# A change to a kernel

A Trainium2 kernel in raw Bass. Each change is traced through the code before it is run; then its result is given, and at the end why.

## The inputs

From the reference program:

~~~python
kernel_name = 'mk_gnn_preln_d4_gnn_r32_1f10a5'
~~~

The reference program's inputs, by name, type and shape:

~~~text
x: float32 [3125, 32]
src: int32 [53125]
dst: int32 [53125]
edge_attr_16: float32 [53125, 16]
edge_type_20: int32 [53125]
L0_gnn_V1: float32 [8, 32, 32]
L0_gnn_a1: float32 [20, 8]
L0_gnn_loop1: float32 [32, 32]
L0_gnn_b1: float32 [32]
L0_gnn_V2: float32 [8, 32, 32]
L0_gnn_a2: float32 [20, 8]
L0_gnn_loop2: float32 [32, 32]
L0_gnn_b2: float32 [32]
L2_gnn_W1f: float32 [80, 64]
L2_gnn_b1f: float32 [64]
L2_gnn_W2f: float32 [64, 32]
L2_gnn_b2f: float32 [32]
L2_gnn_W1b: float32 [80, 64]
L2_gnn_b1b: float32 [64]
L2_gnn_W2b: float32 [64, 32]
L2_gnn_b2b: float32 [32]
L2_gnn_W1n: float32 [64, 64]
L2_gnn_b1n: float32 [64]
L2_gnn_W2n: float32 [64, 32]
L2_gnn_b2n: float32 [32]
L3_gnn_Wq: float32 [32, 32]
L3_gnn_Wk: float32 [32, 32]
L3_gnn_Wv: float32 [32, 32]
L3_gnn_Wo: float32 [32, 32]
~~~

## The kernel

This version passes the check below. Parts that the changes do not touch are left out, as marked.

~~~python
from contextlib import ExitStack
import concourse.bass as bass
from concourse import mybir
ALU = mybir.AluOpType
ACT = mybir.ActivationFunctionType
F32 = mybir.dt.float32
BF16 = mybir.dt.bfloat16
F16 = mybir.dt.float16
I32 = mybir.dt.int32
U32 = mybir.dt.uint32
AX_X = mybir.AxisListType.X
P = 128
N = 3125
E = 53125
R = 20
NBASIS = 8
F = 32
FE = 16
HID = 64
HEADS, DH = 4, 8
LN_EPS = 1e-5
# ... lines 22 to 37 stand in the diff
BANK = 512
class Steps:
    def __init__(self, eng, sem, base=0):
        self.eng, self.sem, self.base, self.count = eng, sem, base, 0
    def done(self, instruction):
        instruction.then_inc(self.sem, 1)
        self.count += 1
        self.eng.wait_ge(self.sem, self.base + self.count)
# ... lines 46 to 65 left out
def build(nc, a, out):
    ctx = ExitStack()
    def sb(stack, name, shape, dt=F32):
        return stack.enter_context(nc.sbuf_tensor(name, shape, dt))
# ... lines 70 to 72 left out
    def sem(stack, name):
        taken.append(stack.enter_context(nc.semaphore(name)))
        return taken[-1]
    def clear_semaphores():
        with nc.Block() as block:
            @block.gpsimd
            def _(pool):
                numbers = sorted(x.num for x in taken)
# ... lines 81 to 83 left out
                        pool.sem_clear(range(first, n + 1))
                        first = following
# ... lines 86 to 92 stand in the diff
            "src_rows": nc.dram_tensor("source_rows", (T, P), F16, kind="Internal").ap(),
            "kv": nc.dram_tensor("kv_table", (NP_, 2 * F), F32, kind="Internal").ap(),
# ... lines 95 to 98 left out
            "iota": sb(ctx, "iota", [P, P]),
# ... lines 100 to 108 left out
            "dcol": sb(ctx, "dst_columns", [1, 2, T], I32),
# ... lines 110 to 117 left out
        with ExitStack() as with_records:
# ... lines 119 to 124 left out
            with ExitStack() as st:
                front, parts = flow_front(nc, a, s, sb, sem, st)
                sum_layer(nc, a, s, d, sb, ps, sem, parts)
                flow_layer(nc, a, s, d, sb, ps, sem, front)
# ... lines 129 to 134 left out
def sort_edges(nc, a, s, d, sb, ps, sem):
    with ExitStack() as st:
        stage = sb(st, "stage", [EP, EC, REC])
        dst = sb(st, "dst_in", [EP, EC], I32)
        src = sb(st, "src_in", [EP, EC], I32)
# ... lines 140 to 145 stand in the diff
            rank = sb(st2, "rank", [EP, NB, EC])
            blk = sb(st2, "block_of_dst", [EP, EC])
            tmp = sb(st2, "int_scratch", [EP, EC], I32)
            tmp2 = sb(st2, "int_scratch2", [EP, EC], I32)
            below = sb(st2, "strictly_below", [P, P])
            run = sb(st2, "running_counts", [EP, NB + 1])
            cnt = sb(st2, "block_counts", [EP, NB])
            tot = sb(st2, "total_counts", [EP, NB])
            toti = sb(st2, "total_counts_int", [EP, NB], I32)
            tiles = sb(st2, "block_tiles", [EP, NB])
# ... lines 156 to 161 stand in the diff
            pcol = ps(st2, "p_column", [P, BANK])
            pdb = ps(st2, "p_block_of_tile", [P, BANK])
            loaded = sem(st2, "dst_loaded")
            staged = sem(st2, "edges_loaded")
            consts = sem(st2, "consts")
# ... lines 167 to 169 left out
            tmap = sem(st2, "tile_map_ready")
            recs = sem(st2, "records_zeroed")
# ... lines 172 to 187 stand in the diff
                    pool.memset(s["ident"][:], 0.0).then_inc(consts, 1)
                    pool.memset(s["identb"][:], 0.0).then_inc(consts, 1)
                    pool.memset(s["ones"][:], 1.0).then_inc(consts, 1)
                    pool.memset(below[:], 0.0).then_inc(consts, 1)
                    pool.iota(s["iota"][:], pattern=[[1, P]], base=0, channel_multiplier=0,
                              allow_small_or_imprecise_dtypes=True).then_inc(consts, 1)
                    pool.iota(s["iotab"][:], pattern=[[1, P]], base=0, channel_multiplier=0,
# ... lines 195 to 201 stand in the diff
                    pool.affine_select(out=below[:], in_=below[:], compare_op=ALU.is_ge, fill=1.0, base=0,
                                       pattern=[[-1, P]], channel_multiplier=1).then_inc(consts, 1)
                    pool.memset(s["rec"][:], 0.0).then_inc(recs, 1)
                    pool.wait_ge(recs, 1)
                    pool.memset(s["rec"][:, :, DSTL:DSTL + 1], -1.0).then_inc(recs, 1)
# ... lines 207 to 219 stand in the diff
                        last = dve.tensor_scalar(mask[:, b, :], blk[:], float(b), None, ALU.is_equal)
                    v.done(last)
                    m2 = mask[:].rearrange("p b c -> p (b c)")
                    v.done(dve.tensor_tensor_scan(rank[:].rearrange("p b c -> p (b c)"), m2, m2, 0.0,
                                                  ALU.add, ALU.max))
                    v.done(dve.memset(run[:, 0:1], 0.0))
                    v.done(dve.tensor_copy(run[:, 1:NB + 1], rank[:, :, EC - 1]))
                    dve.tensor_tensor(cnt[:], run[:, 1:NB + 1], run[:, 0:NB], ALU.subtract)\
# ... lines 228 to 233 stand in the diff
                    v.done(dve.tensor_copy(toti[:], tot[:]))
                    v.done(dve.tensor_scalar(toti[:], toti[:], 7, None, ALU.arith_shift_right))
                    v.done(dve.tensor_copy(tiles[:], toti[:]))
                    v.done(dve.tensor_tensor_scan(upto[:], tiles[:], tiles[:], 0.0, ALU.add, ALU.max))
                    v.done(dve.tensor_tensor(off[:], upto[:], tiles[:], ALU.subtract))
                    v.done(dve.scalar_tensor_tensor(out=off[:], in0=off[:], scalar=float(P),
# ... lines 240 to 243 left out
                    for b in range(NB):
                        last = dve.scalar_tensor_tensor(out=rank[:, b, :], in0=rank[:, b, :],
                                                        scalar=off[:, b:b + 1], in1=mask[:, b, :],
                                                        op0=ALU.add, op1=ALU.mult)
                    v.done(last)
                    v.done(dve.tensor_reduce(blk[:], rank[:].rearrange("p b c -> p c b"), AX_X, ALU.add))
                    v.done(dve.tensor_copy(tmp[:], blk[:]))
                    v.done(dve.tensor_scalar(tmp2[:], tmp[:], P - 1, None, ALU.bitwise_and))
# ... lines 252 to 260 stand in the diff
                    dve.tensor_scalar(s["any_tile"][:], tiles[0:1, :], 1.0, None, ALU.min)
                    v.done(dve.tensor_scalar(tot[0:1, :], upto[0:1, :], -1.0, 0.0, ALU.add, ALU.max))
                    dve.tensor_scalar(s["last_tile"][:], tot[0:1, :], float(OW), None, ALU.mult)
                    dve.tensor_scalar(s["dcol"][:, 0, :], dblk, float(F), None, ALU.mult)
# ... lines 265 to 271 stand in the diff
                              skip_group_check=True).then_inc(counts_ready, 1)
                    pe.wait_ge(cols, 1)
                    pe.matmul(pcol[0:NB, 0:1], upto[0:1, :], s["ones"][0:1, 0:1], start=True, stop=True)\
                        .then_inc(cols, 1)
                    pe.wait_ge(tmap, 1)
# ... lines 277 to 335 stand in the diff
                @block.sync
                def _(sp):
                    front["sp"](sp)
    with ExitStack() as st:
        f = sb(st, "index_scratch", [P, T])
        back = sem(st, "records_back")
        vs = sem(st, "index_steps")
        with nc.Block() as block:
# ... lines 344 to 350 stand in the diff
                dve.wait_ge(back, 16)
                v.done(dve.tensor_copy(s["dstl"][:], s["rec"][:, :, DSTL]))
                v.done(dve.tensor_copy(s["idx_src"][:], s["rec"][:, :, SRC]))
                v.done(dve.tensor_scalar(f[:], s["rec"][:, :, SRC], float(R), None, ALU.mult))
                v.done(dve.tensor_tensor(s["idx_msg"][:], f[:], s["rec"][:, :, TYPE], ALU.add))
def norm_vector(dve, s, v, ln_var, ln_std):
# ... lines 357 to 364 left out
    dve.tensor_scalar(stat[:, 1, :], stat[:, 0, :], 1.0 / F, LN_EPS, ALU.mult, ALU.add).then_inc(ln_var, 1)
    dve.wait_ge(ln_std, 1)
    v.done(dve.reciprocal(stat[:, 3, :], stat[:, 2, :]))
    v.done(dve.scalar_tensor_tensor(out=h3, in0=c3, scalar=0.0, in1=bc(3), op0=ALU.max, op1=ALU.mult))
# ... lines 369 to 380 left out
def copy_transposed(eng, copy, s, pt, turned, taken):
    for c in range((NB + 3) // 4):
        n = min(4 * P, NP_ - 4 * P * c)
        eng.wait_ge(turned, c + 1)
        copy(s["hT"][0:F, 4 * P * c:4 * P * c + n], pt[c % 2][0:F, 0:n]).then_inc(taken, 1)
TURNS = (NB + 3) // 4
def relation_weights(a, sb, sem, st, layer):
    V = sb(st, f"basis{layer}", [F, NBASIS, F])
    coef = sb(st, f"coef{layer}", [F, R * NBASIS])
    W = sb(st, f"w_rel{layer}", [F, R, F])
    Wt = sb(st, f"w_rel_term{layer}", [F, R, F])
    w_in, wstep, w_ready = (sem(st, f"{n}{layer}") for n in ("w_in", "wsteps", "w_ready"))
    def load(sp):
        sp.dma_start(V[:], a[f"L0_gnn_V{layer}"].rearrange("b i o -> i b o")).then_inc(w_in, 16)
        sp.dma_start(coef[:], a[f"L0_gnn_a{layer}"].rearrange("(z r) b -> z (r b)", z=1)
                     .to_broadcast([F, R * NBASIS])).then_inc(w_in, 16)
    def make(eng):
# ... lines 398 to 407 left out
        eng.sem_inc(w_ready, 1)
    return W, load, make, w_ready
def table_stage(nc, a, s, d, sb, ps, sem, st, layer, W, w_ready):
# ... lines 411 to 413 left out
    py = [[ps(st, f"p_message{layer}{i}{j}", [P, BANK]) for j in range(2)] for i in range(2)]
# ... lines 415 to 430 left out
    def dve_part(dve, beside=lambda b: None):
# ... lines 432 to 437 left out
        dve.sem_inc(h_ready, 1)
# ... lines 439 to 445 left out
    def act_part(act, beside=lambda b: None):
        if layer == 1:
            norm_scalar(act, s, ln_var, ln_std)
        for b in range(NB):
# ... lines 450 to 452 left out
            act.copy(y[b % 2][:, half:2 * half], py[b % 2][1][:, 0:half]).then_inc(got[1], 1)
# ... lines 454 to 468 left out
RG, RPT, RBUFS = 11, 3, 4
RGT = RG - RPT
RGROUPS = T // RG
# ... lines 472 to 475 left out
def edge_rows(s, d, sb, sem, st, pt):
    srcf = sb(st, "source_centred", [P, T])
    typf = sb(st, "type_float", [P, T])
    turned = [sb(st, f"{n}_turned", [P, CHUNKS, P], F16) for n in ("src", "type")]
    ready, done, copied, out = (sem(st, f"edge_rows_{n}") for n in ("ready", "done", "copied", "out"))
    def dve_part(dve):
        dve.tensor_scalar(srcf[:], s["rec"][:, :, SRC], float(-MIDDLE), None, ALU.add).then_inc(ready, 1)
        dve.tensor_copy(typf[:], s["rec"][:, :, TYPE]).then_inc(ready, 1)
# ... lines 484 to 506 left out
def add_up_pass(nc, a, s, d, sb, ps, sem, k, init, finish):
    name = f"rel{k}"
    with ExitStack() as st:
        acc = ps(st, f"{name}_acc", [P, 2 * BANK])
        parts = init(st, acc)
        with ExitStack() as st1:
            rows = [sb(st1, f"{name}_rows{b}", [P, RGT, F]) for b in range(RBUFS)]
            hot = [sb(st1, f"{name}_onehot{b}", [P, RG, P]) for b in range(RBUFS)]
            srcs = [sb(st1, f"{name}_sources{b}", [P, RW], F16) for b in range(RBUFS)]
            typs = [sb(st1, f"{name}_types{b}", [R, RW], F16) for b in range(RBUFS)]
            which = [sb(st1, f"{name}_source_onehot{b}", [P, NB, RW], BF16) for b in range(2)]
# ... lines 518 to 526 stand in the diff
            pz = ps(st1, f"p_{name}_terms", [P, 2 * BANK])
            pc = ps(st1, f"p_{name}_coef", [P, BANK])
            gathered = s["moved"][name]
            edge_in = [sem(st1, f"{name}_edge_rows_in{b}") for b in range(RBUFS)]
            (rows_used, hot_ready, which_ready, kinds_ready, pick_done, pick_taken, coef_done, coef_taken, z_done, z_taken,
             msg_ready, used, basis_in, parts_ready, steps) = (
                sem(st1, f"{name}_{n}") for n in
# ... lines 534 to 536 left out
            edges = edge_rows(s, d, sb, sem, st1, pz) if k == 1 else None
            with nc.Block() as block:
                @block.gpsimd
                def _(pool):
                    if k == 1:
                        pool.iota(s["node"][:], pattern=[[P, NB]], base=-MIDDLE, channel_multiplier=1,
                                  allow_small_or_imprecise_dtypes=True).then_inc(parts_ready, 1)
                        pool.iota(s["lane"][:], pattern=[[1, 1]], base=0, channel_multiplier=1,
                                  allow_small_or_imprecise_dtypes=True).then_inc(parts_ready, 1)
                    for g in range(RGROUPS):
                        b = g % RBUFS
                        if g >= RBUFS:
                            pool.wait_ge(rows_used, g - RBUFS + 1)
                        for t in range(RGT):
                            pool.indirect_dma_start(
                                out=rows[b][:, t, :], out_offset=None, in_=d["messages"],
                                in_offset=bass.IndirectOffsetOnAxis(
                                    ap=s["idx_msg"][:, g * RG + t:g * RG + t + 1], axis=0)).then_inc(gathered[b], 16)
# ... lines 555 to 561 stand in the diff
                        edges["sp"](sp)
                    parts["sp"](sp)
                    for g in range(RGROUPS):
                        b = g % RBUFS
                        if g >= RBUFS:
                            sp.wait_ge(which_ready, g - RBUFS + 1)
                            sp.wait_ge(kinds_ready, g - RBUFS + 1)
                        at = (g * RG + RGT) * P
                        for n, x, m in (("src_rows", srcs, P), ("type_rows", typs, R)):
                            sp.dma_start(x[b][:], d[n].rearrange("(z t) e -> z (t e)", z=1)[:, at:at + RW]
                                         .to_broadcast([m, RW])).then_inc(edge_in[b], 16)
                @block.vector
                def _(dve):
# ... lines 575 to 578 left out
                    v.done(dve.tensor_tensor(s["sq"][:], s["xc"][:], top(s["xc"][:]), ALU.subtract))
                    for j, n in enumerate(("h", "xc", "sq")):
# ... lines 581 to 586 stand in the diff
                        dve.wait_ge(parts_ready, 3)
                    def onehots(g):
                        b = g % RBUFS
                        if g >= RBUFS:
                            dve.wait_ge(used, g - RBUFS + 1)
                        for t in range(RG):
                            last = dve.tensor_scalar(hot[b][:, t, :], s["iota"][:],
                                                     s["dstl"][:, g * RG + t:g * RG + t + 1], None, ALU.is_equal)
                        last.then_inc(hot_ready, 1)
                    def sources(g):
                        b = g % RBUFS
                        dve.wait_ge(edge_in[b], 32 * (g // RBUFS) + 32)
                        if g >= 2:
                            dve.wait_ge(pick_done, g - 1)
                        for c in range(NB):
                            last = dve.tensor_scalar(which[g % 2][:, c, :], srcs[b][:], s["node"][:, c:c + 1], None,
                                                     ALU.is_equal)
                        last.then_inc(which_ready, 1)
                    def types(g):
                        if g >= 2:
                            dve.wait_ge(coef_done, g - 1)
                        dve.tensor_scalar(kinds[g % 2][:], typs[g % RBUFS][:], s["lane"][0:R, 0:1], None, ALU.is_equal)\
                            .then_inc(kinds_ready, 1)
                    def weigh(g):
                        dve.wait_ge(z_done, g + 1)
                        dve.wait_ge(coef_taken, g + 1)
# ... lines 613 to 639 stand in the diff
                        act.wait_ge(pick_done, g + 1)
                        if g >= 2:
                            act.wait_ge(z_done, g - 1)
                        act.copy(gT[g % 2][:], pp[g % 2][0:3 * F, 0:RW]).then_inc(pick_taken, 1)
# ... lines 644 to 646 left out
                        act.copy(coef[g % 2][:].rearrange("p t b -> p (t b)"), pc[:, 0:RPT * NBASIS])\
                            .then_inc(coef_taken, 1)
                @block.tensor
                def _(pe):
# ... lines 651 to 663 stand in the diff
                        for c in range(NB):
                            last = pe.matmul(pp[g % 2][0:3 * F, 0:RW], hs[:, c].rearrange("p k f -> p (k f)"),
                                             which[g % 2][:, c, :], start=(c == 0), stop=(c == NB - 1))
                        last.then_inc(pick_done, 1)
                    def gathered_messages(g):
                        b = g % RBUFS
                        pe.wait_ge(hot_ready, g + 1)
                        pe.wait_ge(gathered[b], 16 * RGT * (g // RBUFS) + 16 * RGT)
# ... lines 672 to 692 left out
                    def picked_messages(g):
                        pe.wait_ge(msg_ready, g + 1)
                        for t in range(RPT):
                            last = add(g, RGT + t, msg[g % 2][:, t, :])
                        last.then_inc(used, 1)
                    for g in range(RGROUPS):
# ... lines 699 to 707 stand in the diff
    for bank in banks:
        pe.matmul(bank, s["ones"][0:1, :], zeros[0:1, :], start=True, stop=True, skip_group_check=True)
def relational_layers(nc, a, s, d, sb, ps, sem):
    def layer(k, after, load=None, **more):
# ... lines 712 to 728 left out
    def after_first(st, acc):
        with ExitStack() as st2:
            front = table_stage(nc, a, s, d, sb, ps, sem, st2, 2, W, w_ready)
# ... lines 732 to 744 left out
        layer(1, after_first, load=load_weights, dve=make_weights)
    layer(2, lambda st, acc: residual_norm(nc, s, d, sb, ps, sem, "a", acc))
def residual_norm(nc, s, d, sb, ps, sem, tag, acc):
    with ExitStack() as st:
        vs, ln_var, ln_std, h_ready, h_out = (sem(st, f"{n}_{tag}") for n in
                                              ("res_steps", "ln_var", "ln_std", "h_ready", "h_out"))
        with nc.Block() as block:
            @block.vector
            def _(dve):
# ... lines 754 to 756 left out
                dve.sem_inc(h_ready, 1)
# ... lines 758 to 766 left out
def sum_layer(nc, a, s, d, sb, ps, sem, more):
# ... lines 768 to 770 left out
    GT = G - PT
    with ExitStack() as st:
# ... lines 773 to 776 left out
        with ExitStack() as st2:
            rows = [sb(st2, f"sum_rows{b}", [P, GT, F]) for b in range(bufs)]
            ibuf = [sb(st2, f"sum_index{b}", [P, GT], U32) for b in range(bufs)]
# ... lines 780 to 788 left out
            indexed, hot_ready, which_ready, used, go, pick_done, pick_taken, src_used = (
                sem(st2, f"sum_{n}") for n in ("indexed", "onehot_ready", "source_onehot_ready", "used", "waits",
                                               "pick_done", "pick_taken", "sources_used"))
            with nc.Block() as block:
                @block.gpsimd
                def _(pool):
                    more["pool"](pool)
                    with pool.Fori(0, rounds) as i:
                        for b in range(bufs):
                            pool.wait_ge(indexed, i * bufs + b + 1)
                            pool.sem_inc(go, 1)
                            for t in range(GT):
                                pool.indirect_dma_start(
                                    out=rows[b][:, t, :], out_offset=None, in_=d["nodes"],
                                    in_offset=bass.IndirectOffsetOnAxis(ap=ibuf[b][:, t:t + 1], axis=0))\
                                    .then_inc(gathered[b], 16)
                @block.sync
                def _(sp):
                    with sp.Fori(0, rounds) as i:
                        for b in range(bufs):
                            sp.wait_ge(src_used, i * bufs + b + 1)
                            sp.dma_start(srcs[b][:], d["src_rows"].rearrange("(z t) e -> z (t e)", z=1)
                                         [:, bass.ds((i * bufs + b) * (G * P) + GT * P, PT * P)]
                                         .to_broadcast([P, PT * P])).then_inc(src_in[b], 16)
                    more["sp"](sp)
                @block.vector
                def _(dve):
                    dve.sem_inc(src_used, bufs)
# ... lines 817 to 820 left out
                    for i in range(rounds):
                        for b in range(bufs):
                            g = i * bufs + b
                            dve.wait_ge(used, g + 1)
                            dve.tensor_copy(ibuf[b][:], s["idx_src"][:, bass.ds(g * G, GT)]).then_inc(indexed, 1)
                            for t in range(G):
                                here = hot[b][:, t, :] if t < GT else hotb[b][:, t - GT, :]
                                iota = s["iota"] if t < GT else s["iotab"]
# ... lines 829 to 838 left out
                            dve.sem_inc(src_used, 1)
                    more["dve"](dve)
                @block.scalar
                def _(act):
                    for i in range(rounds):
                        for b in range(bufs):
                            act.wait_ge(pick_done, i * bufs + b + 1 + 2)
                            act.copy(picked[b % 2][:], pp[b % 2][:, 0:PT * 3 * F]).then_inc(pick_taken, 1)
                @block.tensor
                def _(pe):
                    pe.sem_inc(used, bufs)
                    pe.sem_inc(pick_done, 2)
                    pe.wait_ge(zeroed, 2)
                    clear_acc(pe, s, zeros, [acc[:, 0:BANK], acc[:, BANK:2 * BANK]])
                    regs = [pe.alloc_register(f"sum_col{t}") for t in range(G)]
                    for i in range(rounds):
                        for b in range(bufs):
# ... lines 856 to 866 left out
                            for t in range(GT):
                                col = pe.snap(regs[t], min_val=0, max_val=(NB - 1) * F)
# ... lines 869 to 871 left out
                            for t in range(PT):
                                col = pe.snap(regs[GT + t], min_val=0, max_val=(NB - 1) * F)
# ... lines 874 to 882 left out
def flow_front(nc, a, s, sb, sem, st):
# ... lines 884 to 900 left out
    def sp_part(sp):
# ... lines 902 to 906 left out
        sp.dma_start(W1[2 * F:2 * F + FE, 0:HID], w1f[2 * F:2 * F + FE, :]).then_inc(w_in, 16)
        sp.dma_start(W1[2 * F:2 * F + FE, HID:2 * HID], w1b[2 * F:2 * F + FE, :]).then_inc(w_in, 16)
        sp.dma_start(W1[XW - 1:XW, 0:HID], to_row(a["L2_gnn_b1f"])).then_inc(w_in, 16)
        sp.dma_start(W1[XW - 1:XW, HID:2 * HID], to_row(a["L2_gnn_b1b"])).then_inc(w_in, 16)
        sp.dma_start(b2[:, 0:F], to_row(a["L2_gnn_b2f"]).to_broadcast([P, F])).then_inc(w_in, 16)
        sp.dma_start(b2[:, F:2 * F], to_row(a["L2_gnn_b2b"]).to_broadcast([P, F])).then_inc(w_in, 16)
# ... lines 913 to 937 left out
    def pool_part(pool):
        pool.iota(f["iotaj"][:], pattern=[[1, QJ]], base=0, channel_multiplier=0,
                  allow_small_or_imprecise_dtypes=True).then_inc(const, 1)
    return f, {"sp": sp_part, "dve": dve_part, "pool": pool_part}
def flow_layer(nc, a, s, d, sb, ps, sem, front):
    G = 4
    rounds = T // G // BUFS
    stage = stages(rounds)
    with ExitStack() as st:
        W1, W2, b2, Wn1, bn1, Wn2, total, zeros, iotaj, srcj, qm = (
            front[n] for n in ("W1", "W2", "b2", "Wn1", "bn1", "Wn2", "total", "zeros", "iotaj", "srcj", "qm"))
        back = sb(st, "backward_sums", [P, QJ])
        accF = ps(st, "flow_acc_fwd", [P, 2 * BANK])
        accB = ps(st, "flow_acc_bwd", [P, 2 * BANK])
        with ExitStack() as st2:
            ibuf = [sb(st2, f"flow_index{b}", [P, G], U32) for b in range(BUFS)]
            hot = [sb(st2, f"flow_onehot{b}", [P, G, P], BF16) for b in range(BUFS)]
            X = [sb(st2, f"flow_x{b}", [P, G, XW]) for b in range(BUFS)]
# ... lines 956 to 973 left out
            with nc.Block() as block:
                @block.gpsimd
                def _(pool):
                    with pool.Fori(0, rounds) as i:
                        for b in range(BUFS):
                            pool.wait_ge(indexed, i * BUFS + b + 1)
                            pool.sem_inc(go, 1)
                            for t in range(G):
                                pool.indirect_dma_start(
                                    out=X[b][:, t, 0:F], out_offset=None, in_=d["nodes"],
                                    in_offset=bass.IndirectOffsetOnAxis(ap=ibuf[b][:, t:t + 1], axis=0))\
                                    .then_inc(gathered[b], 16)
                @block.vector
                def _(dve):
# ... lines 988 to 991 left out
                    def indices_and_onehots(i, g, b):
                        dve.wait_ge(used, g + 1)
                        dve.tensor_copy(ibuf[b][:], s["idx_src"][:, bass.ds(g * G, G)]).then_inc(indexed, 1)
# ... lines 995 to 1000 left out
                    def messages(i, g, b):
                        dve.wait_ge(m_done, g + 1)
                        dve.tensor_tensor(M[b][:, 0], pH[:, 0:2 * G * F].rearrange("p (t f) -> p t f", f=2 * F),
                                          b2[:].unsqueeze(1).to_broadcast([P, G, 2 * F]), ALU.add).then_inc(m_taken, 1)
                        source_onehot(g, b, 0)
                        dve.wait_ge(m_taken, g + 2)
                        dve.tensor_scalar(M[b][:, 0], M[b][:, 0], 0.0, None, ALU.max).then_inc(ms, 1)
                        source_onehot(g, b, 1)
                        dve.wait_ge(ms, g * MS + 1)
                        dve.tensor_tensor(M[b][:, 1], M[b][:, 0], top(M[b][:, 0]), ALU.subtract).then_inc(ms, 1)
                        source_onehot(g, b, 2)
                        dve.wait_ge(ms, g * MS + 2)
                        dve.tensor_tensor(M[b][:, 2], M[b][:, 1], top(M[b][:, 1]), ALU.subtract).then_inc(ms, 1)
                        source_onehot(g, b, 3)
                        for k in range(3):
                            if k == 2:
                                dve.wait_ge(ms, g * MS + MS)
                            last = dve.tensor_tensor(
                                S[b][:, :, k, :].rearrange("p t (q f) -> p t q f", q=4),
                                top(M[b][:, k])[:, :, F:2 * F].unsqueeze(2).to_broadcast([P, G, 4, F]),
                                qm[:, bass.ds(g * G, G), :].unsqueeze(3).to_broadcast([P, G, 4, F]), ALU.mult)
                        last.then_inc(msg_ready, 1)
# ... lines 1023 to 1027 left out
                def _(act):
                    def edges(i, g, b):
                        act.wait_ge(xt_done, g + 1)
                        act.copy(X[b][:, :, 2 * F:XW], s["rec"][:, bass.ds(g * G, G), 0:FE + 1]).then_inc(ea_copied, 1)
                    def onehots(i, g, b):
                        act.wait_ge(ot_done, g + 1)
                        act.copy(OT[:].rearrange("p t e -> p (t e)"), pOT[:, 0:G * P]).then_inc(ot_copied, 1)
# ... lines 1035 to 1041 left out
                    def inputs(i, g, b):
                        act.wait_ge(xt_done, g + 1 + BUFS)
                        act.copy(XT[:], pXT[0:XW, :]).then_inc(xt_copied, 1)
# ... lines 1045 to 1052 left out
                def _(pe):
                    regs = [[pe.alloc_register(f"flow_col{b}{t}") for t in range(G)] for b in range(BUFS)]
                    def col(b, t):
# ... lines 1056 to 1101 left out
                    pe.sem_inc(used, BUFS)
                    pe.sem_inc(xt_done, BUFS)
                    pe.sem_inc(m_taken, 1)
# ... lines 1105 to 1117 left out
        with ExitStack() as st2:
# ... lines 1119 to 1126 left out
            with nc.Block() as block:
                @block.vector
                def _(dve):
                    v = Steps(dve, vs)
                    dve.tensor_copy(back[:], accB[:, 0:QJ]).then_inc(b_ready, 1)
# ... lines 1132 to 1191 left out
def attention_layer(nc, a, s, d, out, sb, ps, sem):
    with ExitStack() as st:
# ... lines 1194 to 1200 left out
        with ExitStack() as st2:
# ... lines 1202 to 1209 left out
            with nc.Block() as block:
                @block.gpsimd
                def _(pool):
                    pool.memset(pick[:], 0.0).then_inc(pre, 1)
                    for k in range(3):
                        pool.wait_ge(pre, k + 1)
                        pool.affine_select(out=pick[:], in_=pick[:], compare_op=ALU.not_equal, fill=1.0,
                                           base=-k * G * HEADS, pattern=[[-1, G * HEADS], [0, P]],
                                           channel_multiplier=1).then_inc(pre, 1)
# ... lines 1219 to 1257 left out
        with ExitStack() as st2:
            PR = 4
            ibuf = [sb(st2, f"att_index{b}", [P, G], U32) for b in range(BUFS)]
# ... lines 1261 to 1332 left out
                    def messages(i, g, b):
                        dve.wait_ge(e_ready, g + 1)
                        v = Steps(dve, mst, g * 2)
                        v.done(dve.tensor_tensor(msg[b][:, 0, :, 0:F].rearrange("p t (h e) -> p t h e", e=DH),
                                                 KV[b][:, :, F:2 * F].rearrange("p t (h e) -> p t h e", e=DH),
                                                 msg[b][:, 0, :, F:OW].unsqueeze(3).to_broadcast([P, G, HEADS, DH]),
                                                 ALU.mult))
                        split_parts(dve, v, msg[b][:]).then_inc(mparts_ready, 1)
# ... lines 1341 to 1474 left out
                    v.done(dve.tensor_copy(dblk[:, 0:T], s["dcol"][:, 1, :]))
# ... lines 1476 to 1569 left out
~~~

## The check

Each version is built for the chip and then run in the instruction-level simulator with its race detector on. The run must end, and the outputs must be finite and agree with the reference within bounds. A version can fail by a data race, a semaphore race, a deadlock, NaN or inf, wrong values, a read of memory that it has not written, or a refusal by the build. The simulator fills memory that was never written with NaN and refuses most reads of bytes that still belong to an earlier tile.

## Change 1, to the kernel above

~~~diff
--- before.py
+++ after.py
@@ -22,16 +22,16 @@
 NB = (N + P - 1) // P
 NP_ = NB * P
 LAST = N - (NB - 1) * P
-EP, EC = 125, 425
-assert EP * EC == E
+EP = P
+EC = (E + P - 1) // P
+FULL = EC - 1
+REST = E - P * FULL
 G = 8
 BUFS = 5
 T = ((E - NB) // P + NB + BUFS * G - 1) // (BUFS * G) * (BUFS * G)
 ROUNDS = T // G // BUFS
 ONE, DSTL, SRC, TYPE, REC = FE, FE + 1, FE + 2, FE + 3, FE + 4
-SG = 5
-SB = 5
-assert EC % (SG * SB) == 0
+SB = 4
 QJ = (NB // 4) * P + LAST
 NEG = -1.0e30
 OW = F + HEADS
@@ -86,7 +86,7 @@
         taken.clear()
     with ctx:
         d = {
-            "sorted": nc.dram_tensor("sorted_edges", (T * P, REC), F32, kind="Internal").ap(),
+            "sorted": nc.dram_tensor("sorted_edges", ((T + 1) * P, REC), F32, kind="Internal").ap(),
             "messages": nc.dram_tensor("message_table", (NP_ * R, F), F32, kind="Internal").ap(),
             "nodes": nc.dram_tensor("node_table", (NP_, F), F32, kind="Internal").ap(),
             "type_rows": nc.dram_tensor("type_rows", (T, P), F16, kind="Internal").ap(),
@@ -140,6 +140,7 @@
         typ = sb(st, "type_in", [EP, EC], I32)
         row = sb(st, "sorted_row", [EP, EC], U32)
         counts_ready = sem(st, "counts_ready")
+        records_staged = sem(st, "records_staged")
         W, load_weights, make_weights, w_ready = relation_weights(a, sb, sem, st, 1)
         with ExitStack() as st2:
             mask = sb(st2, "block_mask", [EP, NB, EC])
@@ -156,6 +157,9 @@
             upto = sb(st2, "tiles_up_to_block", [EP, NB])
             off = sb(st2, "block_offset", [EP, NB])
             uptoc = sb(st2, "tiles_up_to_block_col", [NB, 1])
+            spare = sb(st2, "spare_row", [P, 1])
+            extra = sb(st2, "extra_row", [P, 1])
+            padded = sem(st2, "padding_set")
             assert T <= NB * F
             tno, past, dblk = s["xc"][0:NB, 0:T], s["sq"][0:NB, 0:T], s["h"][0:1, 0:T]
             pcnt = ps(st2, "p_counts", [P, BANK])
@@ -172,16 +176,25 @@
             with nc.Block() as block:
                 @block.sync
                 def _(sp):
-                    sp.dma_start(dst[:], a["dst"].rearrange("(p c) -> p c", p=EP)).then_inc(loaded, 16)
-                    sp.dma_start(src[:], a["src"].rearrange("(p c) -> p c", p=EP)).then_inc(staged, 16)
-                    sp.dma_start(typ[:], a["edge_type_20"].rearrange("(p c) -> p c", p=EP)).then_inc(staged, 16)
-                    sp.dma_start(stage[:, :, 0:FE], a["edge_attr_16"].rearrange("(p c) f -> p c f", p=EP))\
+                    whole = slice(0, P * FULL)
+                    rest = slice(P * FULL, E)
+                    column = lambda x: x[rest].rearrange("(p c) -> p c", c=1)
+                    sp.dma_start(dst[:, 0:FULL], a["dst"][whole].rearrange("(p c) -> p c", p=P)).then_inc(loaded, 16)
+                    sp.wait_ge(padded, 4)
+                    sp.dma_start(dst[0:REST, FULL:EC], column(a["dst"])).then_inc(loaded, 16)
+                    sp.dma_start(src[:, 0:FULL], a["src"][whole].rearrange("(p c) -> p c", p=P)).then_inc(staged, 16)
+                    sp.dma_start(typ[:, 0:FULL], a["edge_type_20"][whole].rearrange("(p c) -> p c", p=P))\
                         .then_inc(staged, 16)
+                    sp.dma_start(stage[:, 0:FULL, 0:FE], a["edge_attr_16"][whole, :].rearrange("(p c) f -> p c f", p=P))\
+                        .then_inc(staged, 16)
+                    sp.dma_start(src[0:REST, FULL:EC], column(a["src"])).then_inc(staged, 16)
+                    sp.dma_start(typ[0:REST, FULL:EC], column(a["edge_type_20"])).then_inc(staged, 16)
+                    sp.dma_start(stage[0:REST, FULL, 0:FE], a["edge_attr_16"][rest, :]).then_inc(staged, 16)
                     load_weights(sp)
                     sp.wait_ge(recs, 2)
-                    sp.dma_start(d["sorted"].rearrange("(p t) w -> p (t w)", p=P),
+                    sp.dma_start(d["sorted"][0:T * P, :].rearrange("(p t) w -> p (t w)", p=P),
                                  s["rec"][:].rearrange("p t w -> p (t w)")).then_inc(pads, 16)
-                    sp.wait_ge(staged, 48)
+                    sp.wait_ge(staged, 96)
                     sp.wait_ge(pads, 16)
                 @block.gpsimd
                 def _(pool):
@@ -195,7 +208,9 @@
                               allow_small_or_imprecise_dtypes=True).then_inc(consts, 1)
                     pool.iota(tno, pattern=[[1, T]], base=0, channel_multiplier=0,
                               allow_small_or_imprecise_dtypes=True).then_inc(consts, 1)
-                    pool.wait_ge(consts, 7)
+                    pool.iota(spare[:], pattern=[[1, 1]], base=T * P, channel_multiplier=1,
+                              allow_small_or_imprecise_dtypes=True).then_inc(consts, 1)
+                    pool.wait_ge(consts, 8)
                     for m in (s["ident"], s["identb"]):
                         pool.affine_select(out=m[:], in_=m[:], compare_op=ALU.not_equal, fill=1.0, base=0,
                                            pattern=[[-1, P]], channel_multiplier=1).then_inc(consts, 1)
@@ -207,13 +222,17 @@
                     make_weights(pool)
                 @block.scalar
                 def _(act):
-                    act.wait_ge(staged, 48)
-                    act.copy(stage[:, :, SRC], src[:])
-                    act.copy(stage[:, :, TYPE], typ[:])
+                    act.wait_ge(staged, 96)
+                    act.copy(stage[:, :, SRC], src[:]).then_inc(records_staged, 1)
+                    act.copy(stage[:, :, TYPE], typ[:]).then_inc(records_staged, 1)
                 @block.vector
                 def _(dve):
                     v = Steps(dve, vstep)
-                    dve.wait_ge(loaded, 16)
+                    dve.memset(dst[:, FULL:EC], NP_).then_inc(padded, 1)
+                    dve.memset(src[:, FULL:EC], 0).then_inc(padded, 1)
+                    dve.memset(typ[:, FULL:EC], 0).then_inc(padded, 1)
+                    dve.memset(stage[:, FULL, :], 0.0).then_inc(padded, 1)
+                    dve.wait_ge(loaded, 32)
                     v.done(dve.tensor_scalar(tmp[:], dst[:], 7, None, ALU.arith_shift_right))
                     v.done(dve.tensor_copy(blk[:], tmp[:]))
                     for b in range(NB):
@@ -228,6 +247,7 @@
                         .then_inc(counts_ready, 1)
                     v.done(dve.tensor_scalar(tmp2[:], dst[:], P - 1, None, ALU.bitwise_and))
                     v.done(dve.tensor_copy(stage[:, :, DSTL], tmp2[:]))
+                    dve.wait_ge(padded, 4)
                     v.done(dve.memset(stage[:, :, ONE:ONE + 1], 1.0))
                     dve.wait_ge(counts_ready, 2)
                     v.done(dve.tensor_scalar(tot[:], pcnt[0:EP, 0:NB], float(P - 1), None, ALU.add))
@@ -252,9 +272,14 @@
                     v.done(dve.tensor_scalar(tmp[:], tmp[:], 7, None, ALU.arith_shift_right))
                     v.done(dve.scalar_tensor_tensor(out=row[:], in0=tmp2[:], scalar=float(T), in1=tmp[:],
                                                     op0=ALU.mult, op1=ALU.add))
+                    dve.wait_ge(consts, 11)
+                    v.done(dve.tensor_copy(extra[:], dst[:, FULL:EC]))
+                    v.done(dve.scalar_tensor_tensor(out=extra[:], in0=extra[:], scalar=float(NP_), in1=spare[:],
+                                                    op0=ALU.is_ge, op1=ALU.mult))
+                    v.done(dve.tensor_tensor(row[:, FULL:EC], row[:, FULL:EC], extra[:], ALU.add))
                     dve.wait_ge(cols, 2)
                     v.done(dve.tensor_copy(uptoc[:], pcol[0:NB, 0:1]))
-                    dve.wait_ge(consts, 10)
+                    dve.wait_ge(consts, 11)
                     dve.tensor_scalar(past, tno, uptoc[:, 0:1], None, ALU.is_ge).then_inc(tmap, 1)
                     dve.wait_ge(tmap, 2)
                     v.done(dve.tensor_scalar(dblk, pdb[0:1, 0:T], float(NB - 1), None, ALU.min))
@@ -265,7 +290,7 @@
                     dve.tensor_scalar(s["dcol"][:, 1, :], dblk, 1.0, None, ALU.mult)
                 @block.tensor
                 def _(pe):
-                    pe.wait_ge(consts, 10)
+                    pe.wait_ge(consts, 11)
                     pe.wait_ge(counts_ready, 1)
                     pe.matmul(pcnt[:, 0:NB], s["ones"][0:EP, :], cnt[:], start=True, stop=True)
                     pe.matmul(pcnt[:, NB:2 * NB], below[0:EP, :], cnt[:], start=False, stop=True,
@@ -277,59 +302,24 @@
                     pe.matmul(pdb[0:1, 0:T], s["ones"][0:NB, 0:1], past, start=True, stop=True)\
                         .then_inc(tmap, 1)
         with ExitStack() as st2:
-            sbuf = [sb(st2, f"scatter_rows{g}", [EP, SG, REC]) for g in range(SB)]
-            ibuf = [sb(st2, f"scatter_index{g}", [EP, SG], U32) for g in range(SB)]
             sent = s["moved"]["sort"]
-            rows_ready = sem(st2, "rows_ready")
-            index_ready = sem(st2, "index_ready")
-            go = sem(st2, "scatter_waits")
             front = table_stage(nc, a, s, d, sb, ps, sem, st2, 1, W, w_ready)
             with nc.Block() as block:
                 @block.gpsimd
                 def _(pool):
-                    with pool.Fori(0, EC // (SG * SB)) as it:
-                        for g in range(SB):
-                            pool.wait_ge(rows_ready, it * SB + g + 1)
-                            pool.sem_inc(go, 1)
-                            pool.wait_ge(index_ready, it * SB + g + 1)
-                            pool.sem_inc(go, 1)
-                            for c in range(SG):
-                                pool.indirect_dma_start(
-                                    out=d["sorted"], out_offset=bass.IndirectOffsetOnAxis(ap=ibuf[g][:, c:c + 1], axis=0),
-                                    in_=sbuf[g][:, c, :], in_offset=None).then_inc(sent[g], 16)
+                    pool.wait_ge(records_staged, 2)
+                    for c in range(EC):
+                        pool.indirect_dma_start(
+                            out=d["sorted"], out_offset=bass.IndirectOffsetOnAxis(ap=row[:, c:c + 1], axis=0),
+                            in_=stage[:, c, :], in_offset=None).then_inc(sent[c % SB], 16)
                     for g in range(SB):
-                        pool.wait_ge(sent[g], 16 * SG * (EC // (SG * SB)))
-                AHEAD = 3
-                def share(copy):
-                    def beside(b):
-                        if b % 2 and b // 2 < (AHEAD - 1) * SB:
-                            copy(1 + b // 2 // SB, b // 2 % SB)
-                    assert NB // 2 >= (AHEAD - 1) * SB
-                    return beside
+                        pool.wait_ge(sent[g], 16 * len(range(g, EC, SB)))
                 @block.scalar
                 def _(act):
-                    def copy(i, g):
-                        if not (isinstance(i, int) and i == 0):
-                            act.wait_ge(sent[g], i * (16 * SG))
-                        act.copy(sbuf[g][:], stage[:, bass.ds((i * SB + g) * SG, SG), :]).then_inc(rows_ready, 1)
-                    for g in range(SB):
-                        copy(0, g)
-                    front["act"](act, share(copy))
-                    with act.Fori(AHEAD, EC // (SG * SB)) as it:
-                        for g in range(SB):
-                            copy(it, g)
+                    front["act"](act)
                 @block.vector
                 def _(dve):
-                    def copy(i, g):
-                        if not (isinstance(i, int) and i == 0):
-                            dve.wait_ge(sent[g], i * (16 * SG))
-                        dve.tensor_copy(ibuf[g][:], row[:, bass.ds((i * SB + g) * SG, SG)]).then_inc(index_ready, 1)
-                    for g in range(SB):
-                        copy(0, g)
-                    front["dve"](dve, share(copy))
-                    with dve.Fori(AHEAD, EC // (SG * SB)) as it:
-                        for g in range(SB):
-                            copy(it, g)
+                    front["dve"](dve)
                 @block.tensor
                 def _(pe):
                     front["pe"](pe)
@@ -344,7 +334,7 @@
             @block.sync
             def _(sp):
                 sp.dma_start(s["rec"][:].rearrange("p t w -> p (t w)"),
-                             d["sorted"].rearrange("(p t) w -> p (t w)", p=P)).then_inc(back, 16)
+                             d["sorted"][0:T * P, :].rearrange("(p t) w -> p (t w)", p=P)).then_inc(back, 16)
             @block.vector
             def _(dve):
                 v = Steps(dve, vs)
@@ -518,9 +508,10 @@
             kinds = [sb(st1, f"{name}_type_onehot{b}", [R, RW]) for b in range(2)]
             gT = [sb(st1, f"{name}_picked{b}", [3 * F, RW], BF16) for b in range(2)]
             coef = [sb(st1, f"{name}_coef{b}", [P, RPT, NBASIS]) for b in range(2)]
-            terms = sb(st1, f"{name}_terms", [P, RPT, NBASIS, F])
+            terms = sb(st1, f"{name}_terms", [P, RPT, F, NBASIS])
             msg = [sb(st1, f"{name}_messages{b}", [P, RPT, F]) for b in range(2)]
-            V = sb(st1, f"{name}_basis_parts", [3 * F, 3, NBASIS * F])
+            V = sb(st1, f"{name}_basis_parts", [3 * F, 3, F * NBASIS])
+            Vin = sb(st1, f"{name}_basis", [3 * F, NBASIS * F])
             ab = sb(st1, f"{name}_type_coef", [R, NBASIS])
             hs = sb(st1, f"{name}_h_parts", [P, NB, 3, F], BF16)
             pp = [ps(st1, f"p_{name}_picked{b}", [P, BANK]) for b in range(2)]
@@ -555,7 +546,7 @@
                 @block.sync
                 def _(sp):
                     for j in range(3):
-                        sp.dma_start(V[j * F:(j + 1) * F, 0, :].rearrange("i (b o) -> i b o", o=F),
+                        sp.dma_start(Vin[j * F:(j + 1) * F, :].rearrange("i (b o) -> i b o", o=F),
                                      a[f"L0_gnn_V{k}"].rearrange("b i o -> i b o")).then_inc(basis_in, 16)
                     sp.dma_start(ab[:], a[f"L0_gnn_a{k}"]).then_inc(basis_in, 16)
                     if k == 1:
@@ -581,6 +572,8 @@
                         last = dve.tensor_copy(hs[:, :, j, :], top(s[n][:]).rearrange("p (b f) -> p b f", f=F))
                     v.done(last)
                     dve.wait_ge(basis_in, 64)
+                    v.done(dve.tensor_copy(V[:, 0, :].rearrange("p (o b) -> p o b", b=NBASIS),
+                                           Vin[:].rearrange("p (b o) -> p o b", o=F)))
                     v.done(split_parts(dve, v, V[:]))
                     dve.sem_inc(parts_ready, 1)
                     if k == 1:
@@ -613,27 +606,28 @@
                         if g >= 1:
                             dve.wait_ge(msg_ready, g)
                         dve.tensor_tensor(terms[:], pz[:, 0:RPT * NBASIS * F]
-                                          .rearrange("p (t b f) -> p t b f", b=NBASIS, f=F),
-                                          coef[g % 2][:].unsqueeze(3).to_broadcast([P, RPT, NBASIS, F]), ALU.mult)\
+                                          .rearrange("p (t f b) -> p t f b", b=NBASIS, f=F),
+                                          coef[g % 2][:].unsqueeze(2).to_broadcast([P, RPT, F, NBASIS]), ALU.mult)\
                             .then_inc(z_taken, 1)
                     def messages(g):
                         dve.wait_ge(z_taken, g + 1)
                         if g >= 2:
                             dve.wait_ge(used, g - 1)
-                        dve.tensor_reduce(msg[g % 2][:], terms[:].rearrange("p t b f -> p t f b"), AX_X, ALU.add)\
+                        dve.tensor_reduce(msg[g % 2][:], terms[:], AX_X, ALU.add)\
                             .then_inc(msg_ready, 1)
                     for g in range(RGROUPS):
                         onehots(g)
+                        if g >= 2:
+                            weigh(g - 2)
+                        types(g)
+                        if g >= 2:
+                            messages(g - 2)
                         sources(g)
-                        if g >= 1:
-                            weigh(g - 1)
-                        types(g)
-                        if g >= 1:
-                            messages(g - 1)
                         if g == 0 and "dve" in parts:
                             parts["dve"](dve)
-                    weigh(RGROUPS - 1)
-                    messages(RGROUPS - 1)
+                    for g in range(RGROUPS - 2, RGROUPS):
+                        weigh(g)
+                        messages(g)
                 @block.scalar
                 def _(act):
                     for g in range(RGROUPS):
@@ -651,13 +645,13 @@
                     if k == 1:
                         edges["pe"](pe)
                     parts["pe"](pe)
-                    regs = [[pe.alloc_register(f"{name}_col{i}{t}") for t in range(RG)] for i in range(2)]
+                    regs = [[pe.alloc_register(f"{name}_col{i}{t}") for t in range(RG)] for i in range(3)]
                     def add(g, t, rhs):
-                        col = pe.snap(regs[g % 2][t], min_val=0, max_val=(NB - 1) * F)
+                        col = pe.snap(regs[g % 3][t], min_val=0, max_val=(NB - 1) * F)
                         return pe.matmul(acc[:, bass.ds(col, F)], hot[g % RBUFS][:, t, :], rhs,
                                          start=False, stop=True, skip_group_check=True)
                     def pick(g):
-                        pe.load(regs[g % 2], s["dcol"][0:1, 0, g * RG:(g + 1) * RG])
+                        pe.load(regs[g % 3], s["dcol"][0:1, 0, g * RG:(g + 1) * RG])
                         pe.wait_ge(which_ready, g + 1)
                         if g >= 2:
                             pe.wait_ge(pick_taken, g - 1)
@@ -699,9 +693,10 @@
                         pick(g)
                         gathered_messages(g)
                         coefficients(g)
+                        if g >= 2:
+                            picked_messages(g - 2)
                         basis_products(g)
-                        if g >= 1:
-                            picked_messages(g - 1)
+                    picked_messages(RGROUPS - 2)
                     picked_messages(RGROUPS - 1)
         finish(st, acc)
 def clear_acc(pe, s, zeros, banks):
~~~

### Trace

1. The hunks in order.
 - Constants: EP 125→128, EC 425→416, FULL=415, REST=5, SB=4. SG and its assert go.
 - `sorted` gains 128 DRAM rows.
 - New semaphores `records_staged` and `padded`; new [P,1] buffers `spare` and `extra`.
 - SP loads are split into whole and rest; `loaded` target 32, `staged` 96, `padded` 4.
 - Pool: a `spare` iota, so `consts` 7→8 and 10→11.
 - ACT: `records_staged` increments.
 - DVE: four memsets of the last column, a wait, three steps that fix `row[:, FULL:EC]`.
 - PE: `consts` 11.
 - Second sort block: staging buffers and their semaphores go; Pool scatters straight from `stage` and `row`.
 - Read-back is sliced to T*P rows.
 - Relational pass: `terms` and `V` become basis-minor, `Vin` is new, the DVE pipeline deepens from one group to two, PE column registers 2→3 sets, `picked_messages` moves.

2. Sizes. E=53125 and 128·415=53120, so REST=5. T = (414+25+39)//40·40 = 440, so T*P=56320. `stage` per partition falls from 425·80 to 416·80 bytes and the mask shrinks. `spare` and `extra` add a few bytes. The second block loses ten buffers. `Vin` adds 1 KiB to the relational pass. No space concern follows.

3. Does anyone read the padded column before it is filled? DVE issues `dve.memset(dst[:, FULL:EC], NP_).then_inc(padded, 1)` and three like it, on `src`, `typ` and `stage[:, FULL, :]`. The one DMA before `sp.wait_ge(padded, 4)` writes columns 0..414 of `dst`, other bytes. All rest-DMAs come after that wait. `loaded` reaches 32 only with the second DMA, issued after `padded` 4. DVE's first read follows `wait_ge(loaded, 32)`, so both the memset and the DMA are ordered before it.

4. DVE writes `stage[:, :, DSTL]` before its own `wait_ge(padded, 4)`. Is that unordered with the `stage` memset? The Trainium skill warns that program order alone does not make dependent DVE operations safe. Here `loaded` ≥ 32 already implies `padded` ≥ 4 through SP, so the write is ordered. ACT's SRC and TYPE copies wait for `staged` 96: src, typ, attr and three rests make 6·16=96, again after `padded`. Neither wait can be met by a partial set, since each is the full total.

5. Follow a padding edge (p≥5, c=415). dst=3200, and 3200>>7=25, so no mask in 0..24 matches. Rank times mask gives 0, so `blk` is 0 whatever `off` holds. Then `tmp` and `tmp2` come to 0 unless an unseen line shifts them, and row=0·440+0=0. `extra` = (3200≥3200)·spare = 56320+p; row becomes 56320+p, at most 56447, inside 441·128=56448 rows. Real dst are at most 3124, so their `extra` is 0. Padding rows are distinct, and a real edge at row 0 is not overwritten. Counts exclude padding because its mask is zero.

6. `consts`: four memsets, `iota`, `iotab`, `tno`, `spare` make 8; two selects plus `below` make 11. All waiters for 10 moved to 11. DVE waits 11 before reading `spare`. Each of the three new steps is closed by `v.done`. Values below 2^24 stay exact in the fp32 ALU.

7. Scatter. `row` and `stage` come from an earlier Block. ACT's copies are covered by `records_staged` 2; DVE's by `v.done` and the end of the Block, the same boundary on which Pool reads `idx_msg` written by DVE in the previous Block. The attribute DMAs are waited by SP and ACT; pad rows in DRAM by `pads` 16. 416 scatters over four semaphores: len(range(g,416,4))=104 each, waited in full at 1664. The removed `sent` waits guarded only the removed staging buffers. `stage` and `row` are not rewritten while scatters fly. Many more Pool DMAs are queued than before; the Trainium skill mentions a descriptor carveout but gives no count of outstanding DMAs that fails.

8. Read-back takes rows 0..56319, all prefilled by the pad DMA before the scatter. Rows 56320..56324 are never written, and never read.

9. Basis layout. `Vin` gets three DMAs on 96 partitions, plus `ab`: 64, waited. The copy makes V column o·8+b, then `split_parts`. The hidden `basis_products` lines would multiply by V rows, giving pz as (t f b); that slicing is not printed, and whole 256-wide slices fit. `weigh` reads (t f b) with `coef` broadcast over f, and `tensor_reduce` over X sums b into [P,3,32]. Shapes agree with `msg`.

10. Can the deeper pipeline deadlock? RGROUPS=40.
 - g=0,1: DVE runs onehots, types, sources only, and at g=0 `parts["dve"]` if given; PE runs pick, gathered, coefficients, basis_products. If basis_products(1) needs weigh(0), that stands in DVE trip 2 after onehots(2), which waits for nothing.
 - g=20: onehots(20) waits `used` 17, i.e. group 16, done in PE trip 18. weigh(18) needs `z_done` 19, PE trip 18. types(20) needs `coef_done` 19. messages(18) needs `used` 17. sources(20) needs `pick_done` 19. PE trip 20 then has which, kinds and `msg_ready` 19 from messages(18). basis_products(20) needs weigh(19), in DVE trip 21, whose onehots(21) needs `used` 18, from PE trip 19.
 - Tail: basis_products(39) needs weigh(38), which needs `z_done` 39. messages(39) needs `used` 38, from picked_messages(37) in PE trip 39, placed before basis_products(39). No cycle.

11. Are buffers deep enough? picked_messages(g-2) uses regs[(g-2)%3]; pick(g) has loaded g%3, distinct. hot[(g-2)%4] is guarded by `used`. `msg` has two slots guarded by `used` g-1. `terms` has one slot, guarded by `msg_ready` g. `coef` has two: ACT's copy for g must follow weigh(g-2), and its guard lies in left-out lines 644 to 646. `pz` has one: basis_products(g) must follow weigh(g-1), also in left-out lines. The semaphore `z_taken`, incremented by the read of `pz`, exists for these; the printed lines show no gap.

12. PE registers rise from 22 to 33 per pass. The Trainium skill does not say a limit.

13. Forecast: the padding is ordered, the index arithmetic lands in range, the new pipeline has no cycle. The riskiest new access is Pool's direct scatter from `stage` and `row`, closed by `pool.wait_ge(records_staged, 2)` and the Block's end. Remaining doubt lies in the hidden `pz` and `coef` guards and the register count. A pass is expected.

Verdict before the run: it passes the check (chance of passing: 77 in 100).

### Result

The version failed with a data race.

~~~text
RaceCondition: Single-core race (core 0)
READ(rel1_types0) without proper synchronization with prior op WRITE(rel1_types0) that updates rel1_edge_rows_in0 to 32, but this READ only waited on rel1_edge_rows_in0 >= 0. The prior op is SDMA packets on HWDGE queue of SP (qSPDynamicHW) engines 0,1,2,3,4,5,6,7,8,9 (#52 on engine 0).
Prior Instruction I-2999 :  SP DMACopy out=[dt.float16@rel1_types0_set:[[384, 20], [1, 384]]] in=[dt.float16@type_rows_set+1024:[[0, 20], [1, 384]]] queue=qSPDynamicHW mode=Copy oob_is_err=True cce_op=AluOpType.bypass single_packet=False ant_dge_precooked=True  update:S[rel1_edge_rows_in0]+=16
Current Instruction I-3192 : DVE TensorScalarPtr out=[dt.float32@rel1_type_onehot0_set:[[384, 20], [1, 384]]] in=[dt.float16@rel1_types0_set:[[384, 20], [1, 384]], dt.float32@lane_number_set:[[1, 20], [1, 1]]] op0=AluOpType.is_equal reverse0=False op1=AluOpType.bypass reverse1=False apply_transpose=False is_tensor_scalar_addr=False is_scalar_tensor_tensor=False is_tensor_tensor_scan=False negate_second_output=False  update:S[rel1_type_onehot_ready]++1
~~~

## Trying a fix

The message says that DVE's read of `rel1_types0` waited on `rel1_edge_rows_in0` only for 0, while SP's DMA into that buffer raises it to 32. The read is the `tensor_scalar` in `types(g)`, which has no wait on `edge_in`. The loads of `srcs[b]` and `typs[b]` share that semaphore, 16 each, and only `sources(g)` waits for `32 * (g // RBUFS) + 32`. Before the change `sources(g)` stood ahead of `types(g)` and covered it. The diff moved `sources(g)` behind `types(g)` and `messages(g - 2)`, so `types(0)` runs with no wait at all, and every later use of a slot misses its own load. A repair has to supply the full count before the read. A wait inside `types` keeps the new order and no longer depends on its caller; the wait in `sources` may stay.

~~~diff
--- before.py
+++ after.py
@@ -597,4 +597,5 @@
                         last.then_inc(which_ready, 1)
                     def types(g):
+                        dve.wait_ge(edge_in[g % RBUFS], 32 * (g // RBUFS) + 32)
                         if g >= 2:
                             dve.wait_ge(coef_done, g - 1)
~~~

Both row loads have landed before `types` reads. SP reloads a slot only after `which_ready` and `kinds_ready` for its last use, so later increments follow both waits. No cycle arises: the load for g needs only group g - 4, finished trips earlier on DVE, and `onehots(0)` alone runs ahead of it at the start. The remaining risk is a second fault behind this one, likely in left-out guards of `pz` or `coef`, or in the basis layout. Chance of passing: 86 in 100.

The patched version passed the check.

The run confirms that the wait in `types` cures the fault; the patched version was not run on a chip. With the patch `messages(g - 2)`, behind `types(g)`, also waits for both row loads. One wait ahead of `types(g)` in the loop would do as well. The cause's "runs with no wait at all" is false: `dve.wait_ge(parts_ready, 3)` and `dve.wait_ge(basis_in, 64)` come earlier; a wait on `edge_in` was what `types(0)` lacked. The sentence on cycles is too narrow as well: SP's first row loads also stand behind `edges["sp"](sp)` and `parts["sp"](sp)`, whose bodies are partly left out, and DVE has work ahead of `onehots(0)`. In trip 0 `sources(0)`, directly behind `types(0)`, already waits for the same count, so the new wait adds no cycle there.

## Why change 1 failed

A read of bytes that a DMA writes must be ordered after that DMA's completion, here by a wait for the full count. The rule is the message's own, and the Trainium skill's DMA page agrees: a smaller count does not tell which bytes have landed. Before the change DVE's program order, with `sources(g)` first, carried that wait over to the type rows. By the same page a chip could be harmed as well: nothing else printed holds the read until the rows land, so it could compare stale bytes.

The trace in hindsight. Step 10 asked too little, though the order of `onehots`, `types` and `sources` that it gives for the first trips is right. It wrote the new order down, "DVE runs onehots, types, sources only", but tested it only for a cycle. Step 11 asked about slot depth for `regs`, `hot`, `msg`, `terms`, `coef` and `pz`, and never asked who fills `typs`. No step asked which wait `types` had owed to `sources`.

The body of `types` was printed, and its one wait was on `coef_done`, from g=2 on. Step 10's statement that `types(20)` needs `coef_done` 19 is right but concerns the reuse of `kinds`, not the arrival of its input. Comparing the removed order of calls with the added one, with that body in view, would have exposed the lost wait. Step 13 named the scatter as the riskiest access and left this read out; it is false where it places the remaining doubt in the hidden guards and the register count and expects a pass.

To carry over. When a change reorders helper functions on one engine, list for each helper the buffers it reads or writes and the wait that covers each, and check that no wait it relied on sits in a helper that now runs later.
